# A change to a kernel

A Trainium2 kernel in raw Bass. Each change is traced through the code before it is run; then its result is given, and at the end why.

## The inputs

From the reference program:

~~~python
kernel_name = 'mk_flamingo_gated_d4_seqx_r4_d1a5c8'
~~~

The reference program's inputs, by name, type and shape:

~~~text
x: float32 [2, 1024, 256]
ctx_1024: float32 [2, 64, 256]
fside_BxS2_0: float32 [2, 64]
mask_BxSxS2_ik1: int32 [2, 1024, 64]
g_xattn: float32 [4]
g_ffn: float32 [4]
L0_xattn_Wq: float32 [256, 256]
L0_xattn_Wk: float32 [256, 256]
L0_xattn_Wv: float32 [256, 256]
L0_xattn_Wo: float32 [256, 256]
L0_ffn_Wg: float32 [8, 256]
L0_ffn_W1: float32 [8, 256, 1024]
L0_ffn_b1: float32 [8, 1024]
L0_ffn_W2: float32 [8, 1024, 256]
L0_ffn_b2: float32 [8, 256]
L1_xattn_Wq: float32 [256, 256]
L1_xattn_Wk: float32 [256, 256]
L1_xattn_Wv: float32 [256, 256]
L1_xattn_Wo: float32 [256, 256]
L1_ffn_ln1_w: float32 [256]
L1_ffn_ln2_w: float32 [256]
L1_ffn_Wq: float32 [256, 256]
L1_ffn_bq: float32 [256]
L1_ffn_Wk: float32 [256, 64]
L1_ffn_bk: float32 [64]
L1_ffn_Wv: float32 [256, 64]
L1_ffn_bv: float32 [64]
L1_ffn_qn_w: float32 [16]
L1_ffn_kn_w: float32 [16]
L1_ffn_Wg: float32 [16, 16]
L1_ffn_bg: float32 [16]
L1_ffn_Wo: float32 [256, 256]
L1_ffn_bo: float32 [256]
L1_ffn_Wr: float32 [256, 8]
L1_ffn_br: float32 [8]
L1_ffn_W1: float32 [8, 256, 1024]
L1_ffn_b1: float32 [8, 1024]
L1_ffn_W2: float32 [8, 512, 256]
L1_ffn_b2: float32 [8, 256]
L2_xattn_Wq: float32 [256, 256]
L2_xattn_bq: float32 [256]
L2_xattn_Wk: float32 [256, 256]
L2_xattn_bk: float32 [256]
L2_xattn_Wv: float32 [256, 256]
L2_xattn_bv: float32 [256]
L2_ffn_weight_q: int8 [256, 256]
L2_ffn_weight_scale: float32 [256]
L2_ffn_bias: float32 [256]
L3_xattn_ln_media_w: float32 [256]
L3_xattn_ln_media_b: float32 [256]
L3_xattn_ln_lat_w: float32 [256]
L3_xattn_ln_lat_b: float32 [256]
L3_xattn_Wq: float32 [256, 512]
L3_xattn_Wk: float32 [256, 512]
L3_xattn_Wv: float32 [256, 512]
L3_xattn_Wout: float32 [512, 256]
L3_ffn_gate_w: float32 [16, 256]
L3_ffn_w1: float32 [16, 128, 256]
L3_ffn_w2: float32 [16, 256, 128]
L3_ffn_sfc1: float32 [512, 256]
L3_ffn_sfc2: float32 [512, 256]
L3_ffn_sfc3: float32 [256, 512]
~~~

## The kernel

This version passes the check below. Parts that the changes do not touch are left out, as marked.

~~~python
from contextlib import ExitStack
import numpy as np
import concourse.bass as bass
from concourse import mybir
ALU = mybir.AluOpType
ACT = mybir.ActivationFunctionType
AX = mybir.AxisListType
F32 = mybir.dt.float32
F32R = mybir.dt.float32r
BF16 = mybir.dt.bfloat16
I32 = mybir.dt.int32
U32 = mybir.dt.uint32
I8 = mybir.dt.int8
NT = 16
# ... lines 15 to 21 left out
SML = {}
def _layout(table, items):
    at = 0
    for name, n in items:
        table[name] = (at, n)
        at += n
    return at
NCST = _layout(CST, [
    ("ident", 128), ("hm", 8), ("tri", 128), ("ones", 128), ("rst32", 512), ("rst16", 128),
# ... lines 31 to 48 left out
def attention_units():
# ... lines 50 to 54 left out
    ends = [u for u, (b, j, qc, kt) in enumerate(units) if kt == 4 * qc + 3]
    return units, masked, ends
def build(nc, d, out):
    with ExitStack() as ctx:
# ... lines 59 to 61 left out
        psum = ctx.enter_context(nc.psum_tensor("psum", [128, 8, 512], F32))
# ... lines 63 to 82 left out
        X = view(0, NT, 256)
# ... lines 84 to 106 left out
        ident, ones = cst("ident"), cst("ones")
# ... lines 108 to 114 left out
        s_x, s_bn, s_rs, s_xn = sem("x_tile"), sem("bn_stats"), sem("rstd"), sem("xn_tile")
# ... lines 116 to 139 left out
        def pe_turn(e, r, i, need, src=xn):
# ... lines 141 to 144 left out
            for t in range(2):
                for k in range(2):
                    m = e.transpose(pt[:, t, k, :], src(2 * i + t)[:, 128 * k:128 * k + 128], ident)
            m.then_inc(s_tp, 1)
        def act_turn(e, r, i, cols=None):
# ... lines 150 to 154 left out
            else:
                for k in range(2):
                    m = e.activation(ov[:, :, k, :], pt[:, :, k, :], ACT.Identity, bias=cols[1][:, k:k + 1],
# ... lines 158 to 189 left out
        def dve_begin(e):
            e.wait_ge(s_const, 48)
            e.tensor_copy(idb, ident)
# ... lines 193 to 270 left out
        def act_queries(e, L, c):
# ... lines 272 to 274 left out
            for n in (2 * c, 2 * c + 1):
# ... lines 276 to 278 left out
                if L == 2:
                    e.activation(dst, psum[:, bk, :], ACT.Identity, bias=sml("bqc")[:, o:o + 1]).then_inc(s_q, 1)
# ... lines 281 to 331 left out
        def pe_tr_o(e, L, t):
# ... lines 333 to 337 left out
            for k in range(2):
                m = e.transpose(pt[:, k, :], ON[:, t % 2, 128 * k:128 * k + 128], ident)
# ... lines 340 to 450 left out
        def pe_turn0(e, i):
# ... lines 452 to 455 left out
            elif i >= 6:
                e.wait_ge(s_xt, 8 + i - 1)
            for t in range(2):
                for k in range(2):
                    m = e.transpose(pt[:, t, k, :], xn(2 * i + t)[:, 128 * k:128 * k + 128], ident)
# ... lines 461 to 475 left out
        def pe_xattn0(e):
# ... lines 477 to 485 left out
            for g in range(1, 5):
# ... lines 487 to 489 left out
                for t in range(4 * g - 4, 4 * g):
# ... lines 491 to 495 left out
                    elif t >= 4:
# ... lines 497 to 538 left out
        def pe_xattn(e, L):
            pe_heads(e, L)
            B = 16 * L
            for i in range(NT + 5):
# ... lines 543 to 545 left out
                if 0 <= t < NT:
# ... lines 547 to 549 left out
                    for h in range(2):
# ... lines 551 to 553 left out
                        for q in range(4):
                            m = e.transpose(pt[:, q, :], EXA[:, t % 2, 128 * (4 * h + q):128 * (4 * h + q) + 128], ident)
# ... lines 556 to 717 left out
        f0_OH = [view(f0_w + 64 * i, 8, n) for i, n in enumerate((8, 8, 16))]
        f0_SC = [view(f0_w + 256 + 64 * i, 8, n) for i, n in enumerate((8, 8, 16))]
# ... lines 720 to 778 left out
        def pe_rows(e, x):
            xg = f0_Xg[:, x % 2]
            e.wait_ge(s_rin[x % 2], 32 * (x // 2 + 1))
            for k in range(2):
                if x:
                    e.wait_ge(s_xpd, 3 * (x - 1) + k + 1)
                for a in range(4):
                    m = e.transpose(psum[:, k, 128 * a:128 * a + 128], xg[:, a, 128 * k:128 * k + 128], ident)
# ... lines 787 to 792 left out
            for k in range(2):
                m = e.transpose(p2[:, k, :], xg[0:28, 4, 128 * k:128 * k + 128], ident[0:28, 0:28])
# ... lines 795 to 810 left out
        def pe_down0(e, x):
            e.wait_ge(s_w2d, 2 * x + 2)
            for a in range(5):
# ... lines 814 to 817 left out
                elif a == 1 and x < 7:
                    e.wait_ge(s_xpd, 3 * x + 6)
                elif x:
# ... lines 821 to 1079 left out
        AT_SPREAD = {u + 4: c for c, u in enumerate(ENDS)}
        AT_GATE = {u + (8 if c < 15 else 7): c for c, u in enumerate(ENDS)}
# ... lines 1082 to 1084 left out
        RING1_AT = {s: i for i, s in enumerate(RING1)}
# ... lines 1086 to 1206 left out
        def pe_steps1(e, part):
            PL = psum[:, 0, 0:128].rearrange("p (t e) -> p t e", t=NT)
            for step in ORDER[part]:
# ... lines 1210 to 1212 left out
                elif step[0] == "t":
# ... lines 1214 to 1221 left out
        def pe_ffn1(e):
# ... lines 1223 to 1266 left out
            def turn(j):
# ... lines 1268 to 1270 left out
                for k in range(2):
                    m = e.transpose(psum[:, 0, 128 * k:128 * k + 128], f1_XG[:, j % 2, 128 * k:128 * k + 128], ident)
                m.then_inc(s_bt, 1)
            def up(j):
# ... lines 1275 to 1280 left out
                for c in (1, 0):
                    for f in range(4):
                        for k in range(2):
                            at = 512 * c + 128 * f
                            m = mm(e, psum[:, bk + c, 128 * f:128 * f + 128], f1_WS[:, j % 2, k, at:at + 128],
# ... lines 1286 to 1569 left out
        def pool_ffn1(e):
# ... lines 1571 to 1597 left out
            for u, (b, j, qc, kt) in enumerate(UNITS):
# ... lines 1599 to 1625 left out
        s_qtu, s_qk, s_qm = sem("quant_turned"), sem("quant_kept"), sem("quant_prod")
        s_qsc, s_qbi, s_scp, s_mk = sem("quant_scaled"), sem("quant_biased"), sem("scores_kept"), sem("mask_ready")
        def after2(t):
            return t + 1 + max(t - 3, 0)
        def after8(t):
            return t + 1 + min(t + 4, NT)
        def sp_mid(e):
            e.wait_ge(s_bu, 2 * NB1)
            e.dma_start(m_MI, d["mask"]).then_inc(s_late, 16)
            for t in range(8):
                e.wait_ge(s_gth[t], GTH1[t] + 32)
            e.dma_start(view(oW, 4096), d["w3a"]).then_inc(s_w3, 16)
        def sp_early(e):
            e.dma_start(m_CN, d["ctx"]).then_inc(s_late, 16)
            e.dma_start(view(oA + 1280, 128).bitcast(I32), d["q8"]).then_inc(s_late, 16)
        def dve_early(e, j):
            if j == 2:
                e.wait_ge(s_xb, NT)
                e.wait_ge(s_late, 32)
                settle(e, dve, e.bn_stats(ST[:, 15, :], m_CN))
                e.bn_aggr(MV[:, 15, :], ST[:, 15, :]).then_inc(s_bn, 1)
                e.tensor_copy(m_WB, view(oA + 1280, 2, 64).bitcast(I8)).then_inc(s_wb, 1)
            if j == 3:
                e.tensor_scalar(m_GW, sml("wsb"), TG[:, 6:7], None, ALU.mult)
                e.tensor_scalar(m_GB, sml("q8b"), TG[:, 6:7], None, ALU.mult).then_inc(s_wb, 1)
            if j == 4:
                e.wait_ge(s_rs, 65)
                e.tensor_scalar(m_CN, m_CN, MV[:, 15, 0:1], RS[:, 15:16], ALU.subtract, ALU.mult).then_inc(s_xn, 1)
            if 5 <= j < 5 + NT:
                t = j - 5
                settle(e, dve, e.scalar_tensor_tensor(out=xs(t), in0=xn(t), scalar=TG[:, 5:6], in1=xs(t), op0=ALU.mult,
                                                      op1=ALU.add))
        def dve_combine1(e, t):
            e.wait_ge(s_gth[t % 8], GTH1[t % 8] + 16 * (t // 8 + 1))
            e.scalar_tensor_tensor(out=xs(t), in0=m_G[t], scalar=TG[:, 5:6], in1=xs(t), op0=ALU.mult,
                                   op1=ALU.add).then_inc(s_x, 1)
            e.wait_ge(s_x, 48 + t + 1)
            dve_stats(e, t)
        def act_keys2(e):
            e.wait_ge(s_kb, 3)
            for h in range(8):
                m = e.activation(KB.rearrange("p o b (h l) -> p o b h l", h=8)[:, :, :, h, :],
                                 KC.rearrange("p o (b l) -> p o b l", b=2), ACT.Copy, scale=cst("hm")[:, h:h + 1])
            m.then_inc(s_kb, 1)
        def dve_mid(e):
            for t in range(NT):
                dve_combine1(e, t)
                if t == 1:
                    dve_heads(e, 2)
                if t == 7:
                    e.wait_ge(s_late, 48)
                    e.tensor_scalar(m_AM.rearrange("p t l -> p (t l)"), m_MI, 1.0, NEG, ALU.is_equal,
                                    ALU.mult).then_inc(s_mk, 1)
                if t >= 5 and t % 4 in (1, 2):
                    y = 4 * (t // 4 - 1) + 2 * (t % 4 - 1)
                    dve_norm(e, 65 + 4 * (t // 4), y)
                    dve_norm(e, 65 + 4 * (t // 4), y + 1)
            for t in range(12, NT):
                dve_norm(e, 65 + t - t % 2 + 2, t)
            for i in range(NT + 8):
                t = i
                if t < NT:
                    e.wait_ge(s_scp, t + 1)
                    if t >= 2:
                        e.wait_ge(s_sb, 16 + t - 1)
                    settle(e, dve, e.tensor_reduce(MX[:, t % 2, :], SXA[:, t % 2, :].rearrange("p (h l) -> p h l", h=16),
                                                   AX.X, ALU.max))
                    e.tensor_scalar(MX[:, t % 2, :], MX[:, t % 2, :], NEG * 1e-10, None, ALU.max).then_inc(s_mx, 1)
                t = i - 7
                if 0 <= t < NT:
                    e.wait_ge(s_qbi, t + 1)
# ... lines 1697 to 1702 stand in the diff
                    if t >= 3:
                        e.wait_ge(s_x, 64 + after8(t - 3))
                    e.scalar_tensor_tensor(out=m_V[:, t % 3, :], in0=psum[:, 6, 0:256], scalar=m_XSC[:, t:t + 1],
                                           in1=m_GW, op0=ALU.mult, op1=ALU.mult).then_inc(s_qsc, 1)
                t = i - 3
                if 0 <= t < NT:
                    pv = psum[:, 4, 0:272].rearrange("p (q n) -> p q n", q=8)
                    rc = RC[:, t % 2, :].rearrange("p (q h) -> p q h", h=2)
                    e.wait_ge(s_pv, PVB[2] + t + 1)
                    settle(e, dve, e.reciprocal(rc, pv[:, :, 32:34]))
                    e.tensor_tensor(m_ON[:, t % 2, :].rearrange("p (q h c) -> p q h c", q=8, h=2),
                                    pv[:, :, 0:32].rearrange("p q (h c) -> p q h c", h=2), bc(rc, 3, 16),
                                    ALU.mult).then_inc(s_on, 1)
                    e.wait_ge(s_on, ONB[2] + t + 1)
                    e.scalar_tensor_tensor(out=xs(t), in0=m_ON[:, t % 2, :], scalar=TG[:, 2:3], in1=xs(t), op0=ALU.mult,
                                           op1=ALU.add).then_inc(s_x, 1)
                    e.wait_ge(s_x, 64 + after2(t))
                    dve_stats(e, t)
                t = i - 8
                if 0 <= t < NT:
                    dve_norm(e, 81 + after8(t), t)
                t = i - 4
                if 0 <= t < NT:
                    dve_norm(e, 81 + after2(t), t)
                    e.wait_ge(s_xn, 81 + after2(t))
                    settle(e, dve, e.tensor_reduce(m_AMX[:, t:t + 1], xn(t), AX.X, ALU.max, apply_absolute_value=True))
                    settle(e, dve, e.tensor_scalar(m_XSC[:, t:t + 1], m_AMX[:, t:t + 1], 1e-6, 1.0 / 127, ALU.max, ALU.mult))
                    settle(e, dve, e.reciprocal(m_INV[:, t:t + 1], m_XSC[:, t:t + 1]))
                    if t >= 3:
                        e.wait_ge(s_qh, t - 2)
# ... lines 1733 to 1738 stand in the diff
            for s in range(2):
                e.wait_ge(s_rout[s], ROUT1[s] + 16 * len(range(s, NB1, 2)))
            for t in range(NT):
                if t >= 8:
                    e.wait_ge(s_gth[t % 8], GTH1[t % 8] + 16)
                pool_gather(e, yb1, f1_SLI, t, m_G[t], t % 8)
                if t >= 6 and t % 4 == 2:
                    pool_rstds(e, 65 + t - 2, t - 6, 4)
                if t == 1:
                    e.memset(NMAG, -MAG).then_inc(s_mk, 1)
                    pool_heads(e, 2)
            pool_rstds(e, 65 + 14, 12, 2)
            pool_rstds(e, 65 + 16, 14, 2)
            for i in range(NT + 7):
                t = i
                if t < NT:
                    sv = SXA[:, t % 2, :].rearrange("p (h l) -> p h l", h=16)
                    e.wait_ge(s_mx, 32 + t + 1)
                    e.tensor_tensor(sv, sv, bc(MX[:, t % 2, :], 2, 64), ALU.subtract).then_inc(s_sb, 1)
                t = i - 7
                if 0 <= t < NT:
                    pool_rstd(e, 81 + after8(t), t, 1e-10, 1.0 + 1e-5)
                t = i - 3
                if 0 <= t < NT:
                    pool_rstd(e, 81 + after2(t), t)
                t = i - 6
                if 0 <= t < NT:
                    e.wait_ge(s_qsc, t + 1)
                    e.tensor_tensor(m_V[:, t % 3, :], m_V[:, t % 3, :], m_GB, ALU.add).then_inc(s_qbi, 1)
        def pe_turn6(e, i):
            pt = psum[:, 7, :].rearrange("p (t k q) -> p t k q", t=2, k=2)
            e.wait_ge(s_xn, 81 + after8(2 * i + 1))
            if i:
                e.wait_ge(s_xt, 48 + i)
            for t in range(2):
                for k in range(2):
                    m = e.transpose(pt[:, t, k, :], xn(2 * i + t)[:, 128 * k:128 * k + 128], ident)
            m.then_inc(s_tp, 1)
        def act_turn6(e, i):
            pt = psum[:, 7, :].rearrange("p (t k q) -> p t k q", t=2, k=2)
            ov = XT[:, :, 256 * i:256 * i + 256].rearrange("p k (t q) -> p t k q", t=2)
            e.wait_ge(s_tp, 48 + i + 1)
            for k in range(2):
                m = e.activation(ov[:, :, k, :], pt[:, :, k, :], ACT.Identity, bias=sml("lbc")[:, k:k + 1],
                                 scale=sml("lwc")[:, k:k + 1])
            m.then_inc(s_xt, 1)
        def pe_mid(e):
            pe_heads(e, 2)
            e.wait_ge(s_mk, 2)
            e.wait_ge(s_wb, 2)
            for i in range(NT + 9):
                t = i
                if t < NT:
                    e.wait_ge(s_scp, t) if t else e.wait_ge(s_vp, 3)
                    e.wait_ge(s_q, 16 + 2 * (t // 4) + 2)
                    for k in range(2):
                        mm(e, psum[:, k, :], qT[:, k, 128 * t:128 * t + 128], KB[:, k, t // 8, :], True, False)
                        m = mm(e, psum[:, k, :].rearrange("p (h l) -> p h l", h=8), idb, bc(m_AM[:, t, :], 1, 8), False, True)
                    m.then_inc(s_sc, 1)
                    if t < 3:
                        pe_queries(e, 2, t + 1)
                t = i - 6
                if 0 <= t < NT:
                    e.wait_ge(s_qk, t + 1)
                    e.wait_ge(s_qsc, t) if t else e.wait_ge(s_xt, 48)
                    for k in range(2):
                        m = mm(e, psum[:, 6, 0:256], m_QTT[:, t % 3, k, :], m_WB[:, k, :], k == 0, k == 1)
                    m.then_inc(s_qm, 1)
                t = i - 2
                if 0 <= t < NT:
                    e.wait_ge(s_ex, 32 + t + 1)
                    e.wait_ge(s_ea, 16 + t) if t else e.wait_ge(s_q, 22)
                    for q in range(8):
                        m = e.transpose(psum[:, 2 + q // 4, 128 * (q % 4):128 * (q % 4) + 128],
                                        EXA[:, t % 2, 128 * q:128 * q + 128], ident)
                    m.then_inc(s_te, 1)
                t = i - 3
                if 0 <= t < NT:
                    e.wait_ge(s_ea, 16 + t + 1)
                    e.wait_ge(s_on, ONB[2] + t) if t else e.wait_ge(s_q, 24)
                    for q in range(8):
                        m = mm(e, psum[:, 4, 34 * q:34 * q + 34], EV[:, t % 2, q, :], VP[:, t // 8, q, :], True, True)
                    m.then_inc(s_pv, 1)
                t = i - 5
                if 0 <= t < NT:
                    pb = psum[:, 5, 0:128].bitcast(BF16)
                    e.wait_ge(s_qh, t + 1)
                    if t:
                        e.wait_ge(s_qk, t)
                    for k in range(2):
                        m = e.transpose(pb[:, 128 * k:128 * k + 128], m_QH[:, t % 3, 128 * k:128 * k + 128], idb)
                    m.then_inc(s_qtu, 1)
                if i >= 10 and i % 2 == 0:
                    pe_turn6(e, (i - 10) // 2)
                if i == 17:
# ... lines 1834 to 1841 stand in the diff
            e.wait_ge(s_mk, 2)
            for i in range(NT + 9):
                t = i
                if t < NT:
                    e.wait_ge(s_sc, 32 + t + 1)
                    if t >= 2:
                        e.wait_ge(s_ex, 32 + t - 1)
                    e.activation(SXA[:, t % 2, :], psum[:, 0:2, :].rearrange("p a n -> p (a n)"), ACT.Copy).then_inc(s_scp, 1)
                    if t < 3:
                        act_queries(e, 2, t + 1)
                t = i - 1
                if 0 <= t < NT:
                    e.wait_ge(s_sb, 16 + t + 1)
                    if t >= 2:
                        e.wait_ge(s_te, 32 + t - 1)
                    e.activation(EXA[:, t % 2, :], SXA[:, t % 2, :], ACT.Exp).then_inc(s_ex, 1)
                t = i - 2
                if 0 <= t < NT:
                    e.wait_ge(s_te, 32 + t + 1)
                    if t >= 2:
                        e.wait_ge(s_pv, PVB[2] + t - 1)
                    e.activation(EV[:, t % 2].rearrange("p q n -> p (q n)"), psum[:, 2:4, :].rearrange("p a n -> p (a n)"),
                                 ACT.Copy).then_inc(s_ea, 1)
                t = i - 5
                if 0 <= t < NT:
                    e.wait_ge(s_q1, t + 1)
                    if t >= 3:
                        e.wait_ge(s_qtu, t - 2)
                    e.activation(m_QH[:, t % 3, :], m_Q1[:, t % 3, :], ACT.Identity, bias=NMAG).then_inc(s_qh, 1)
                    e.wait_ge(s_qtu, t + 1)
                    if t >= 3:
                        e.wait_ge(s_qm, t - 2)
                    e.activation(m_QTT[:, t % 3].rearrange("p k n -> p (k n)"), psum[:, 5, 0:128].bitcast(BF16),
                                 ACT.Copy).then_inc(s_qk, 1)
                if i >= 10 and i % 2 == 0:
                    act_turn6(e, (i - 10) // 2)
                if 17 <= i < 23 and STAGES >= 7:
                    act_side3(e, FIRST3[i - 17])
        x3_WQ, x3_WK, x3_WV = view(oW, 2, 512), view(oW + 1024, 2, 512), view(oW + 2048, 2, 512)
        x3_WO, x3_CN, x3_CT = view(oW + 3072, 4, 256), m_CN, view(oCTX, 2, 128)
        x3_K1, x3_K2 = rview(o, 2, 2, 1088), rview(oW + 4096, 2, 2, 1088)
        x3_Q1, x3_Q2 = rview(o + 4352, 3, 2, 512), rview(oAW, 3, 2, 512)
        x3_VF, x3_P, x3_AC = view(o + 7424, 2, 9, 128), view(o + 9728, 4, 2, 512), view(o + 13824, 2, 2, 512)
        x3_MX, x3_M1, x3_NM = view(o + 15872, 4, 2, 3), view(o + 15896, 4, 2), view(o + 15904, 4, 65)
        x3_SM, x3_RC = view(oAW + 3072, 512), view(oAW + 3584, 512)
        x3_OE = [view(oW + 8448 + 1024 * p, 1024) for p in range(3)] + [view(oW + 15360, 1024)]
        s_mi, s_mo, s_lo3 = sem("side_made"), sem("side_kept"), sem("low_parts")
        s_one = sem("ones_rows")
        s_am, s_ar = sem("rough_scores"), sem("rough_maxima")
        s_pa, s_oc = sem("keys_summed"), sem("values_kept")
        s_rc3 = sem("divisors_made")
        FIRST3 = [("k", 0, 0), ("k", 0, 1), ("q", 0, 0), ("v", 0, 0), ("v", 0, 1), ("q", 1, 0), ("k", 0, 2), ("v", 0, 2),
                  ("m", 0, 0)]
        FIRST_BANK3 = (0, 1, 2, 3, 0, 1, 7, 4, 7)
        def side3(G, j):
            n = G // 2
            if j == 3 and G:
                return ("s", G - 1, 0)
            if j == 1 and G + 2 < 16:
                return ("q", G + 2, 0)
            if j in (2, 4, 5) and n + 1 < 8:
                return ("v" if G % 2 else "k", n + 1, (2, 4, 5).index(j))
            if 6 <= j <= 7 and G in (8, 9):
                return ("o", G - 2, j - 6)
            if j == 8 and G + 1 < 16:
                return ("m", G + 1, 0)
            return None
        SIDE3 = FIRST3 + [side3(G, j) for G in range(16) for j in range(9) if side3(G, j)] + [
            ("o", 14, 0), ("s", 15, 0), ("o", 14, 1), ("o", 15, 0), ("o", 15, 1)]
        SIDE3_AT = {s: i for i, s in enumerate(SIDE3)}
        SIDE3_BANK = {s: FIRST_BANK3[i] if i < 9 else 7 for i, s in enumerate(SIDE3)}
        SIDE3_BANK.update({("o", 14, 0): 6, ("s", 15, 0): 0, ("o", 15, 0): 1, ("o", 15, 1): 2})
        SIDE3_WAS = {s: next((x for x in SIDE3[:i][::-1] if SIDE3_BANK[x] == SIDE3_BANK[s]), None) for i, s in enumerate(SIDE3)}
        SIDE3_KEPT = {s: sum({"k": 4, "q": 4, "o": 0}.get(x[0], 1) for x in SIDE3[:i + 1]) for i, s in enumerate(SIDE3)}
        SIDE3_LOW = {s: sum({"k": 2, "q": 2, "m": 1}.get(x[0], 0) for x in SIDE3[:i + 1]) for i, s in enumerate(SIDE3)}
# ... lines 1917 to 1925 left out
        def pe_side3(e, s):
            kind, a, c = s
            bk, was = SIDE3_BANK[s], SIDE3_WAS[s]
            if was is not None:
                if was[0] == "o":
                    e.wait_ge(s_x, 96 + tiles3(was[1], was[2])[1] + 1)
                else:
                    if was[0] in "kqm":
                        e.wait_ge(s_lo3, SIDE3_LOW[was])
                    if was[0] in "vms":
                        e.wait_ge(s_mo, SIDE3_KEPT[was])
            if s == ("o", 14, 0):
                e.wait_ge(s_xt, 61)
            if kind in "kv":
                b, p, rows = a // 4, a % 4, 128 if c < 2 else 64
                src = XT[:, :, 1024 * b + 512 * c:1024 * b + 512 * c + 512] if c < 2 else x3_CT[:, :, 64 * b:64 * b + 64]
# ... lines 1942 to 1945 left out
            elif kind == "v":
# ... lines 1947 to 1950 left out
            elif kind == "q":
# ... lines 1952 to 1955 left out
            elif kind == "m":
                e.wait_ge(s_mx, 48 + a + 1)
                for t in range(4):
                    m = e.transpose(psum[0:65, bk, 128 * t:128 * t + 128], x3_NM[:, t, :], ident)
            elif kind == "s":
                e.wait_ge(s_pa, 8 * a + 8 - (a == 15))
                for x in range(2):
                    m = mm(e, psum[64 * x:64 * x + 64, bk, :], ones[:, 0:64], x3_AC[:, a % 2, x, :], True, a < 15)
                for x in range(2 if a == 15 else 0):
                    m = mm(e, psum[64 * x:64 * x + 64, bk, :], ones[0:64, 0:64], x3_P[0:64, 143 % 4, x, :], False, True)
            else:
                e.wait_ge(s_on, 40 + a + 1 + (c if a == 15 else 0))
                for y, t in enumerate(tiles3(a, c)):
                    for p in range(4):
                        m = mm(e, psum[:, bk, 256 * y:256 * y + 256], x3_OE[p][:, 128 * (t % 8):128 * (t % 8) + 128],
                               x3_WO[:, p, :], p == 0, p == 3)
            m.then_inc(s_mi, 1)
        def act_side3(e, s):
            kind, a, c = s
            if kind == "o":
                return
            bk = SIDE3_BANK[s]
            e.wait_ge(s_mi, SIDE3_AT[s] + 1)
            if kind == "k":
                for x in range(2):
                    e.activation(x3_K1[high3(x), a % 2, x, keys3(c)], psum[high3(x), bk, 0:512 if c < 2 else 64],
                                 ACT.Copy).then_inc(s_mo, 1)
                for x in range(2):
                    e.wait_ge(s_mo, SIDE3_KEPT[s] - 3 + x)
                    e.activation(x3_K1[high3(1 - x), a % 2, x, keys3(c)], x3_K1[high3(x), a % 2, x, keys3(c)],
                                 ACT.Copy).then_inc(s_mo, 1)
            elif kind == "v":
                if c < 2:
                    m = e.activation(x3_VF[:, a % 2, 4 * c:4 * c + 4, :].rearrange("p x n -> p (x n)"), psum[:, bk, :],
                                     ACT.Copy)
                else:
                    m = e.activation(x3_VF[0:64, a % 2, 8, :], psum[0:64, bk, 0:128], ACT.Copy)
                m.then_inc(s_mo, 1)
            elif kind == "q":
                for x in range(2):
                    e.activation(x3_Q1[high3(x), a % 3, x, :], psum[high3(x), bk, :], ACT.Copy).then_inc(s_mo, 1)
                for x in range(2):
                    e.wait_ge(s_mo, SIDE3_KEPT[s] - 3 + x)
                    e.activation(x3_Q2[high3(x), a % 3, x, :], x3_Q1[high3(x), a % 3, x, :], ACT.Copy).then_inc(s_mo, 1)
            elif kind == "m":
                e.activation(x3_Q2[0:64, a % 3, 1, :], psum[0:64, bk, :], ACT.Copy).then_inc(s_mo, 1)
            else:
                if a:
                    e.wait_ge(s_rc3, 4 * a)
                e.activation(x3_SM, psum[:, bk, :], ACT.Copy).then_inc(s_mo, 1)
        def dve_side3(e, s):
            kind, a, c = s
            bk = SIDE3_BANK[s]
            if kind in "kq":
                for x in range(2):
                    r = high3(x)
                    e.wait_ge(s_mo, SIDE3_KEPT[s] - 3 + x)
                    if kind == "k":
                        lo, hi = x3_K2[r, a % 2, x, keys3(c)], x3_K1[r, a % 2, x, keys3(c)]
                    else:
                        lo, hi = x3_Q1[high3(1 - x), a % 3, x, :], x3_Q1[r, a % 3, x, :]
                    e.scalar_tensor_tensor(out=lo, in0=psum[r, bk, 0:64 if (kind, c) == ("k", 2) else 512], scalar=1.0, in1=hi,
                                           op0=ALU.mult, op1=ALU.subtract).then_inc(s_lo3, 1)
            elif kind == "m":
                e.wait_ge(s_mi, SIDE3_AT[s] + 1)
                e.tensor_copy(x3_Q2[64:65, a % 3, 0, :], psum[64:65, bk, :]).then_inc(s_lo3, 1)
            elif kind == "o":
                e.wait_ge(s_mi, SIDE3_AT[s] + 1)
                for y, t in enumerate(tiles3(a, c)):
                    e.scalar_tensor_tensor(out=xs(t), in0=psum[:, bk, 256 * y:256 * y + 256], scalar=TG[:, 3:4], in1=xs(t),
                                           op0=ALU.mult, op1=ALU.add).then_inc(s_x, 1)
# ... lines 2027 to 2032 stand in the diff
            return [0] if j == 8 else [2 * j + 1, 2 * j + 2]
# ... lines 2034 to 2040 stand in the diff
            if at % 17 == 0:
                e.wait_ge(s_lo3, SIDE3_LOW["q", G, 0])
                e.wait_ge(s_mo, SIDE3_KEPT["k", n, 1 if G == 0 else 2])
            if at == 17:
                e.wait_ge(s_ar, 17)
            elif G:
# ... lines 2047 to 2052 stand in the diff
                for t in range(4):
                    for a in range(2):
                        m = mm(e, psum[:, bk, 128 * t + 64 * a:128 * t + 64 * a + 64],
                               x3_Q1[:, G % 3, a, 128 * t:128 * t + 128], x3_K1[:, n % 2, a, 1024:1088], True, True)
            else:
                t, a, c = (i - 1) // 4, (i - 1) // 2 % 2, (i - 1) % 2
                m = mm(e, psum[:, bk, :], x3_Q1[:, G % 3, a, 128 * t:128 * t + 128],
                       x3_K1[:, n % 2, a, 512 * c:512 * c + 512], True, True)
            m.then_inc(s_am, 1)
        def dve_rough3(e, G, i):
            bk, at = rough3(G, i)
            e.wait_ge(s_am, at + 1)
            if i == 0:
                m = e.tensor_reduce(x3_MX[:, :, :, 2], psum[:, bk, :].rearrange("p (t a l) -> p t a l", t=4, a=2), AX.X, ALU.max)
            else:
                t, a, c = (i - 1) // 4, (i - 1) // 2 % 2, (i - 1) % 2
                m = e.tensor_reduce(x3_MX[:, t, a, c:c + 1], psum[:, bk, :], AX.X, ALU.max)
            m.then_inc(s_ar, 1)
        def dve_maxima3(e, G):
            e.wait_ge(s_ar, 17 * G + 17)
            settle(e, dve, e.tensor_reduce(x3_M1, x3_MX, AX.X, ALU.max))
            for a in range(2):
                m = e.tensor_scalar(x3_NM[:, :, 64 * (1 - a)], x3_M1[:, :, a], -1.0, None, ALU.mult)
            m.then_inc(s_mx, 1)
        def pe_scores3(e, G, j):
            n, g, rows = G // 2, 9 * G + j, 128 if j < 8 else 64
            kt = slice(128 * j, 128 * j + rows)
            if g >= 2:
                e.wait_ge(s_ex, 48 + g - 1)
            for a in range(2):
                mm(e, psum[0:rows, 2 * (g % 2) + a, :], x3_K1[:, n % 2, a, kt], x3_Q1[:, G % 3, a, :], True, False)
            if j == 0:
                e.wait_ge(s_mo, SIDE3_KEPT["m", G, 0])
                e.wait_ge(s_lo3, SIDE3_LOW["m", G, 0])
            for a in range(2):
                r = slice(0, 65 if a == 0 else 128)
                m = mm(e, psum[0:rows, 2 * (g % 2) + a, :], x3_K2[r, n % 2, a, kt], x3_Q2[r, G % 3, a, :], False, True)
            m.then_inc(s_sc, 1)
        def values_turn3(j):
            return {3: (0, 1, 2), 6: (3, 4, 5), 8: (6, 7, 8)}.get(j, ())
        def next_turn3(G, j):
            return {2: (0,), 4: (1, 2), 5: (3,)}.get(j, ()) if G == 15 else ()
        def pe_values3(e, G, j):
            n, g, rows = G // 2, 9 * G + j, 128 if j < 8 else 64
            e.wait_ge(s_ex, 48 + g + 1)
            if j == 0 and G:
                e.wait_ge(s_oc, G)
            for a in range(2):
                m = mm(e, psum[64 * a:64 * a + 64, 4, :], x3_VF[0:rows, n % 2, j, 64 * a:64 * a + 64], x3_P[0:rows, g % 4, a, :],
                       j == 0, j == 8)
            m.then_inc(s_pv, 1)
        def act_weigh3(e, G, j):
            g, rows = 9 * G + j, 128 if j < 8 else 64
            e.wait_ge(s_sc, 48 + g + 1)
            if g >= 4:
                e.wait_ge(s_pv, 50 + g - 3)
                e.wait_ge(s_pa, 8 * ((g - 4) // 9) + max((g - 4) % 9, 1))
            bk = 2 * (g % 2)
            e.activation(x3_P[0:rows, g % 4].rearrange("p a n -> p (a n)"),
                         psum[0:rows, bk:bk + 2, :].rearrange("p a n -> p (a n)"), ACT.Exp, scale=0.125).then_inc(s_ex, 1)
        def act_values3(e, G):
            b, p, h = block3(G)
            e.wait_ge(s_pv, 50 + 9 * G + 9)
            e.activation(x3_OE[p][:, 512 * h:512 * h + 512], psum[:, 4, :], ACT.Copy).then_inc(s_oc, 1)
        def quarters3(G, j):
            if G == 15:
                return [0, 1] if j == 3 else [2, 3] if j == 4 else []
            if G % 2:
                return [j - 3] if 3 <= j <= 6 else []
            return [0] if j == 5 else [1, 2] if j == 6 else [3] if j == 7 else []
        def dve_divisors3(e, G, i):
            if i == 0:
                e.wait_ge(s_mo, SIDE3_KEPT["s", G, 0])
                if G:
                    e.wait_ge(s_on, 40 + G)
            e.reciprocal(x3_RC[:, 128 * i:128 * i + 128], x3_SM[:, 128 * i:128 * i + 128]).then_inc(s_rc3, 1)
        def pool_divide3(e, G):
            b, p, h = block3(G)
            e.wait_ge(s_rc3, 4 * G + 4)
            e.wait_ge(s_oc, G + 1)
            ov = x3_OE[p][:, 512 * h:512 * h + 512]
            e.tensor_tensor(ov, ov, x3_RC, ALU.mult).then_inc(s_on, 1)
        def dve_divide3(e, G, c):
            b, p, h = block3(G)
            e.wait_ge(s_rc3, 4 * G + c.stop // 128)
            e.wait_ge(s_oc, G + 1)
            ov = x3_OE[p][:, 512 * h + c.start:512 * h + c.stop]
            e.tensor_tensor(ov, ov, x3_RC[:, c], ALU.mult).then_inc(s_on, 1)
        def pool_sum3(e, G, j):
            g, rows = 9 * G + j, 128 if j < 8 else 64
            ac = x3_AC[0:rows, G % 2]
            e.wait_ge(s_ex, 48 + g + 1)
            if j == 1:
                if G >= 2:
                    e.wait_ge(s_mi, SIDE3_AT["s", G - 2, 0] + 1)
                m = e.tensor_tensor(ac, x3_P[:, (g - 1) % 4], x3_P[:, g % 4], ALU.add)
            else:
                e.wait_ge(s_pa, 8 * G + j - 1)
                m = e.tensor_tensor(ac, ac, x3_P[0:rows, g % 4], ALU.add)
            m.then_inc(s_pa, 1)
        def sp_xattn3(e):
            e.wait_ge(s_xt, 57)
            e.wait_ge(s_x, 96)
            e.dma_start(view(oW + 12288, 3072), d["w3b"][:, 8192:8192 + 3072]).then_inc(s_w3, 16)
            e.wait_ge(s_sc, 48 + 144)
            e.dma_start(view(oW + 4096, 4096), d["w3b"][:, 0:4096]).then_inc(s_wm, 16)
            e.wait_ge(s_x, 112)
            e.dma_start(view(oW + 8192, 4096), d["w3b"][:, 4096:8192]).then_inc(s_wm, 16)
        PL3 = psum[:, 5, 0:256].rearrange("p (t e) -> p t e", t=NT)
        def pe_next3(e, i):
            if i == 1:
                e.wait_ge(s_mo, SIDE3_KEPT["s", 14, 0])
            if i < 8:
                pe_turn(e, 7, i, (s_xn, 113 + 2 * i + 2))
            if i:
                pe_logits(e, 7, 2 * i - 2, PL3, sml("wg3"), 16)
                pe_logits(e, 7, 2 * i - 1, PL3, sml("wg3"), 16)
        def pe_xattn3(e):
            e.wait_ge(s_xn, 65)
            e.wait_ge(s_x, 96)
            for k in range(2):
                m = e.transpose(psum[:, 5, 128 * k:128 * k + 128], x3_CN[:, 128 * k:128 * k + 128], ident)
            m.then_inc(s_tp, 1)
# ... lines 2176 to 2182 stand in the diff
            e.wait_ge(s_mo, SIDE3_KEPT[FIRST3[7]])
            e.wait_ge(s_lo3, SIDE3_LOW[FIRST3[7]])
            e.wait_ge(s_one, 1)
            for G in range(16):
                for j in range(9):
                    pe_scores3(e, G, j)
                    if (G, j) == (15, 8):
                        pe_side3(e, ("o", 14, 0))
                    for v in values_turn3(j):
                        pe_values3(e, G, v)
                    if side3(G, j):
                        pe_side3(e, side3(G, j))
                    if j < 8 and G + 1 < 16:
                        for i in rough_step3(j):
                            pe_rough3(e, G + 1, i)
                    if j == 8 and G + 2 < 16:
                        pe_rough3(e, G + 2, 0)
                    for i in next_turn3(G, j):
                        pe_next3(e, i)
            for s in SIDE3[-4:]:
                pe_side3(e, s)
            for i in range(4, 9):
                pe_next3(e, i)
        def act_xattn3(e):
            e.wait_ge(s_tp, 57)
            for k in range(2):
                m = e.activation(x3_CT[:, k, :], psum[:, 5, 128 * k:128 * k + 128], ACT.Identity,
                                 bias=sml("mbc")[:, k:k + 1], scale=sml("mwc")[:, k:k + 1])
            m.then_inc(s_xt, 1)
            for s in FIRST3[6:]:
                act_side3(e, s)
            for G in range(16):
                for j in range(9):
                    act_weigh3(e, G, j)
                    if j == 8:
                        act_values3(e, G)
                    if side3(G, j):
                        act_side3(e, side3(G, j))
                    for i in next_turn3(G, j):
                        act_turn(e, 7, i)
            act_side3(e, ("s", 15, 0))
            for i in range(4, 8):
                act_turn(e, 7, i)
# ... lines 2226 to 2232 stand in the diff
            dve_maxima3(e, 0)
            dve_side3(e, FIRST3[8])
            dve_rough3(e, 1, 0)
            for G in range(16):
                for j in range(9):
                    if j == 8 and G + 1 < 16:
                        dve_maxima3(e, G + 1)
                    if side3(G, j):
                        dve_side3(e, side3(G, j))
                    if j == 8 and G + 2 < 16:
                        dve_rough3(e, G + 2, 0)
                    if j < 8 and G + 1 < 16:
                        for i in rough_step3(j):
                            dve_rough3(e, G + 1, i)
                    if G:
                        for i in quarters3(G, j):
                            dve_divisors3(e, G - 1, i)
                    if (G, j) == (15, 4):
                        dve_divide3(e, 14, slice(0, 512))
                    if G in (9, 11) and 2 <= j <= 5:
                        dve_norm(e, 113 + 2 * (G - 9) + j - 1, 2 * (G - 9) + j - 2)
            dve_side3(e, ("o", 14, 0))
            for t in range(8, 10):
                dve_norm(e, 113 + t + 1, t)
            for i in range(2):
                dve_divisors3(e, 15, 2 * i)
                dve_divisors3(e, 15, 2 * i + 1)
                dve_divide3(e, 15, slice(256 * i, 256 * i + 256))
            dve_side3(e, ("o", 14, 1))
            dve_side3(e, ("o", 15, 0))
            for t in range(10, 14):
                dve_norm(e, 113 + t + 1, t)
            dve_side3(e, ("o", 15, 1))
        def pool_xattn3(e):
            e.wait_ge(s_x, 96)
            e.wait_ge(s_xt, 57)
            for n in range(2):
                settle(e, pool, e.tensor_scalar(x3_K2[0:64, n, 1, :], bc(ones[0:64, 0], 1, 1088), 0.0, None, ALU.mult))
                settle(e, pool, e.tensor_copy(x3_K2[64:65, n, 0, :], bc(ones[64:65, 0], 1, 1088)))
                settle(e, pool, e.tensor_copy(x3_K2[0:1, n, 1, :], bc(ones[0:1, 0], 1, 1088)))
            e.sem_inc(s_one, 1)
            for G in range(16):
                for j in range(1, 9):
                    if (G, j) == (15, 8):
                        continue
                    pool_sum3(e, G, j)
                    if 1 <= G < 15 and j == 7:
                        pool_divide3(e, G - 1)
                if G in (8, 9):
                    for i in range(2):
                        for t in tiles3(G - 2, i):
                            pool_rstd(e, 113 + t + 1, t)
            for t in range(8, NT, 2):
                pool_rstds(e, 113 + t + 2, t, 2)
        f3_W1, f3_W2 = view(oW + 4096, 16, 2, 128), view(oW + 8192, 16, 256)
        f3_F1, f3_F2, f3_F3 = view(oW + 12288, 2, 512), view(oW + 13312, 2, 512), view(oW + 14336, 4, 256)
        f3_HS = view(o, 4, 2048)
        f3_w = o + 8192
        f3_Lg, f3_W12 = view(f3_w + 3200, NT, 16), view(f3_w + 3456, 2, NT)
        f3_GW = view(oT + 378, 16)
        f3_SLOT, f3_SLI = view(f3_w + 3488, 32), view(f3_w + 3520, 32).bitcast(U32)
        f3_S1 = view(f3_w + 3600, 2, 512)
        f3_q = f3_w + 4624
        f3_XG, f3_XGT, f3_H = view(f3_q, 4, 256), view(f3_q + 1024, 3, 2, 128), view(f3_q + 1792, 2, 128)
        f3_HTT, f3_Y, f3_SGM = view(f3_q + 2048, 2, 128), view(f3_q + 2304, 3, 256), view(f3_q + 3072, 2, 128)
        f3_G = view(oW + 4096, 32, 256)
        s_sg, s_hs = sem("shared_gate"), sem("shared_h")
        GTH3 = (384, 368, 368, 160, 32, 32, 32, 32)
        RIN3, ROUT3 = (336, 320, 16, 16), (208, 192, 16)
# ... lines 2302 to 2323 left out
        def pe_shared_up(e, n, behind=None):
# ... lines 2325 to 2328 left out
            for i, w in enumerate((f3_F1, f3_F2)):
# ... lines 2330 to 2375 left out
        def pe_ffn3(e):
# ... lines 2377 to 2392 left out
            def turn(j):
# ... lines 2394 to 2396 left out
                for k in range(2):
                    m = e.transpose(psum[:, j % 2, 128 * k:128 * k + 128], f3_XG[:, j % 4, 128 * k:128 * k + 128], ident)
# ... lines 2399 to 2407 left out
            def lift(j):
# ... lines 2409 to 2411 left out
                e.transpose(psum[:, 4 + j % 2, 0:128], f3_H[:, j % 2, :], ident).then_inc(s_bl, 1)
# ... lines 2413 to 2621 left out
def constants():
# ... lines 2623 to 2627 left out
    put("ident", np.eye(128))
# ... lines 2629 to 2646 left out
def lay_out(i):
# ... lines 2648 to 2686 left out
    def put(name, v):
        at, n = SML[name]
        s[:, at:at + n] = v
# ... lines 2690 to 2730 left out
~~~

## The check

Each version is built for the chip and then run in the instruction-level simulator with its race detector on. The run must end, and the outputs must be finite and agree with the reference within bounds. A version can fail by a data race, a semaphore race, a deadlock, NaN or inf, wrong values, a read of memory that it has not written, or a refusal by the build. The simulator fills memory that was never written with NaN and refuses most reads of bytes that still belong to an earlier tile.

## Change 1, to the kernel above

~~~diff
--- before.py
+++ after.py
@@ -1697,6 +1697,9 @@
                     e.tensor_tensor(xs(t), m_V[:, t % 3, :], xs(t), ALU.add).then_inc(s_x, 1)
                     e.wait_ge(s_x, 64 + after8(t))
                     dve_stats(e, t)
+                    if i == 21:
+                        for k in ROUGH_TAKEN[i]:
+                            dve_rough3(e, 0, rough_order3(0)[k])
                 t = i - 6
                 if 0 <= t < NT:
                     e.wait_ge(s_qm, t + 1)
@@ -1733,6 +1736,9 @@
                     e.tensor_scalar(m_Q1[:, t % 3, :], xn(t), m_INV[:, t:t + 1], MAG, ALU.mult, ALU.add).then_inc(s_q1, 1)
                 if 18 <= i and STAGES >= 7:
                     dve_side3(e, FIRST3[i - 18])
+                if i > 21:
+                    for k in ROUGH_TAKEN[i]:
+                        dve_rough3(e, 0, rough_order3(0)[k])
         def pool_mid(e):
             pool_rstd(e, 65, 15)
             e.wait_ge(s_bu, 2 * NB1)
@@ -1834,8 +1840,14 @@
                     e.wait_ge(s_w3, 16)
                     e.wait_ge(s_xt, 52)
                     e.wait_ge(s_scp, NT)
+                if i == 20:
+                    for k in ROUGH_EARLY[i]:
+                        pe_rough3(e, 0, rough_order3(0)[k])
                 if 17 <= i < 23 and STAGES >= 7:
                     pe_side3(e, FIRST3[i - 17])
+                if i > 20:
+                    for k in ROUGH_EARLY[i]:
+                        pe_rough3(e, 0, rough_order3(0)[k])
         def act_mid(e):
             act_keys2(e)
             act_heads(e, 2)
@@ -2027,6 +2039,8 @@
                 for t in tiles3(a, c):
                     e.wait_ge(s_x, 96 + t + 1)
                     dve_stats(e, t)
+        ROUGH_EARLY = {20: (0, 1), 21: (2,), 22: (3,), 23: (4, 5), 24: (6, 7)}
+        ROUGH_TAKEN = {21: (0, 1), 22: (2, 3), 23: (4, 5)}
         def rough_order3(G):
             return list(range(17)) if G else [*range(1, 17), 0]
         def rough_step3(j):
@@ -2034,7 +2048,7 @@
         def rough3(G, i):
             k = rough_order3(G).index(i)
             if G == 0:
-                return (5, 6, 2, 3)[k % 4], k
+                return (2, 5, 3, 6)[k % 4], k
             return 5 + (17 * G + k) % 2, 17 * G + k
         def pe_rough3(e, G, i):
             n, (bk, at) = G // 2, rough3(G, i)
@@ -2047,6 +2061,12 @@
                 e.wait_ge(s_ar, at - 1)
             elif at >= 4:
                 e.wait_ge(s_ar, at - 3)
+            elif at == 1:
+                e.wait_ge(s_qk, NT)
+            elif at == 2:
+                e.wait_ge(s_mo, SIDE3_KEPT["v", 0, 0])
+            elif at == 3:
+                e.wait_ge(s_qsc, NT)
             if i == 0:
                 if G == 0:
                     e.wait_ge(s_mo, SIDE3_KEPT["k", 0, 2])
@@ -2176,7 +2196,7 @@
             e.wait_ge(s_xt, 57)
             pe_side3(e, FIRST3[6])
             pe_side3(e, FIRST3[7])
-            for r in rough_order3(0):
+            for r in rough_order3(0)[8:]:
                 pe_rough3(e, 0, r)
             pe_side3(e, FIRST3[8])
             pe_rough3(e, 1, 0)
@@ -2226,7 +2246,7 @@
         def dve_xattn3(e):
             e.wait_ge(s_x, 96)
             e.memset(x3_NM, 0.0)
-            for i, r in enumerate(rough_order3(0)):
+            for i, r in enumerate(rough_order3(0)[6:]):
                 dve_rough3(e, 0, r)
                 if i == 4:
                     dve_side3(e, FIRST3[6])
~~~

### Trace

1. The hunks, in order.
 - dve_mid, after the t = i-7 stats: at i == 21, `dve_rough3` for k = 0, 1. Touches banks 2 and 5, x3_MX, s_am, s_ar.
 - dve_mid, end of trip: for i > 21, k = 2, 3 and then 4, 5.
 - pe_mid: `pe_rough3` k = 0, 1 at i == 20 before the side step; after it k = 2, 3, (4,5), (6,7) at i = 21..24. Touches s_am and banks 2, 5, 3, 6.
 - New tables ROUGH_EARLY and ROUGH_TAKEN.
 - rough3: the G == 0 bank cycle becomes (2, 5, 3, 6).
 - pe_rough3: new waits for at = 1 (s_qk), 2 (s_mo) and 3 (s_qsc).
 - pe_xattn3: the G = 0 loop starts at k = 8.
 - dve_xattn3: it starts at k = 6, and its `i == 4` now means k = 10.

2. Tables. pe_mid runs i = 0..24 and reads keys 20..24. dve_mid runs i = 0..23 and reads keys 21..23. PE issues k = 0..7 and then 8..16; DVE takes 0..5 and then 6..16. Both are complete and in order, and at = k for G = 0, so the s_am and s_ar counts match. Closed.

3. Are the operands ready for k = 0 at PE i = 20? at = 0 waits `s_lo3` for q(0,0), which is 2+2+2 = 6, and `s_mo` for k(0,1), which is 8. All four K1 writes of each key chunk are in those 8. The DVE writes of Q1's other half are in s_lo3 = 6, and DVE itself waited on s_mo 9 and 10, ACT's two reads of bank 2. Columns 0..1023 of K1 suffice for i = 1..16. Bank 2 is therefore also free of q(0,0). Closed by `e.wait_ge(s_lo3, SIDE3_LOW["q", G, 0])`.

4. Can PE stall for ever at i = 20? s_lo3 = 6 comes from DVE i = 20. That trip needs s_qm >= 15 (t = 14), which PE incremented earlier in its own i = 20, and s_qbi >= 14 from Pool i = 19. DVE's q step needs s_mo 9 and 10 from ACT i = 19, after s_mi = 3 from PE i = 19. No cycle. The k = 1 wait, s_qk >= 16, needs ACT i = 20 with s_q1 16 (DVE i = 19) and s_qtu 16 (PE i = 20, earlier in the trip). Closed.

5. Free banks for k = 1..3.
 - Bank 5: the last m_QTT transpose is t = 15, kept at s_qk 16, which is waited for.
 - Bank 3: v(0,0) was issued at PE i = 20. Its KEPT value is 4+4+4+1 = 13, and k = 2 at i = 21 waits for it.
 - Bank 6: the last product is t = 15 at PE i = 21. DVE reads it at i = 21 and raises s_qsc to 16; k = 3 at i = 22 waits for 16.

 All three close on the new waits.

6. Later deadlock test.
 - DVE i = 21 takes k = 0, 1 (s_am 1, 2 from PE i = 20) and then waits s_qm 16 from PE i = 21. PE i = 21 needs s_mo 13 from ACT i = 20.
 - DVE i = 22 takes k = 2, 3. PE i = 22 needs s_xn 81+30 = 111 for pe_turn6(6), from DVE i = 21, and s_qsc 16 from DVE i = 21.
 - DVE i = 23 norms t = 15 to s_xn 113, makes the q(1,0) low parts (s_mo 15 and 16 from ACT i = 22) and takes k = 4, 5. PE i = 23 issues those after s_ar >= 1 and >= 2.
 - PE i = 24 runs pe_turn6(7) after s_xn 113, then k = 6 (s_ar >= 3) and k = 7 (s_ar >= 4).

 No cycle.

7. What follows on PE? k = 5 sits in bank (2, 5, 3, 6)[5 % 4] = 5, 512 columns wide. Its reader is DVE i = 23: `e.tensor_reduce(x3_MX[:, t, a, c:c + 1], psum[:, bk, :], AX.X, ALU.max)`, which raises s_ar to 6. After i = 24 comes pe_xattn3, whose opening lines are printed whole:
 `e.wait_ge(s_xn, 65)`, `e.wait_ge(s_x, 96)`, then `e.transpose(psum[:, 5, 128 * k:128 * k + 128], ...)`.
 These overwrite columns 0..255 of bank 5. Does any wait put them after s_ar = 6?
 - s_x reaches 96 at DVE i = 22 (64 + after8(15) = 64+32), before that reduce.
 - s_xn >= 65 is old. The strongest s_xn wait, 113 in pe_turn6(7), is met by the norm in DVE i = 23, which precedes the rough reads of that trip.
 - k = 6 and k = 7 wait only for s_ar 3 and 4, the latter covering k = 0..3.
 - s_xt >= 55 in pe_turn6(7) comes from ACT i = 22, which does not wait for DVE's k = 5.

 The first PE wait at s_ar 6 is that of k = 9, after the transposes. In the old order every G = 0 rough product came after these transposes and after `e.wait_ge(s_xt, 57)`, so the bank was not yet holding a rough score. The write after read is unordered.

8. How close are they in time? k = 4 and 5 are issued at PE i = 23, and DVE must reduce both at 512 elements each, a PSUM read in 1x mode. PE meanwhile has four short transposes (possibly delayed by ACT's s_xt) and two matmuls. The Trainium skill on PSUM says a TensorE write and a VectorE read on one bank and quadrant at once raise PSUM_COLLISION; in any case the accesses overlap in bytes with no semaphore between them.

9. Remaining places.
 - ACT reads the context transposes from bank 5 after s_tp 57, and PE then waits s_xt 57 before k = 9. Closed.
 - G = 0, k = 16 uses bank 2; rough (1, 0) waits `s_ar` 17 before scores g = 1 write banks 2 and 3. Closed.
 - FIRST3[6] and [7] use banks 7 and 4; the order of DVE's side step at k = 10 needs nothing later from PE than k = 11, and k = 14, the next s_ar >= 11 wait, follows. Closed.
 - x3_MX at o + 15872 is now written in mid. Whether a mid buffer lies there rests on views left out, so that stays open. The memset covers only x3_NM.

10. Weighing: the waits on entry to each early product are sound, and no cycle exists. The fault is on the exit side: the context transpose in bank 5 is issued with no wait for DVE's read of rough product k = 5. It is unordered on every schedule, and the race detector is on. The forecast is a data race on PSUM bank 5 between PE's transpose and DVE's reduce.

Verdict before the run: it fails with a data race (chance of passing: 4 in 100).

### Result

The version failed with a data race.

~~~text
PsumBankConflict: PSUM bank conflict (core 0): PE WRITE(psum) and the earlier DVE READ(psum) both use PSUM bank 5, partitions 0-31, and nothing orders them: the earlier instruction is DVE instruction #1544 and engine PE is only synchronized with DVE instructions through #1540.
Prior Instruction I-20097 : DVE TensorReduce wait:S[rough_scores]>=6 out=[dt.float32@arena_set+48679:[[53200, 128], [1, 1]]] in=[dt.float32@psum_set+2560:[[4096, 128], [1, 512]]] op=AluOpType.max axis=AxisListType.X  update:S[rough_maxima]++1
Current Instruction I-7222 :  PE Matmult wait:S[x_tile]>=96 out=[dt.float32@psum_set+2560:[[4096, 128], [1, 128]]] in=[dt.float32@arena_set+49184:[[53200, 128], [1, 128]], dt.float32@arena_set+15392:[[53200, 128], [1, 128]]] start_tensor_calc=True stop_tensor_calc=True is_transpose=True tile_size=(128, 128) tile_position=(0, 0) 
~~~

## Trying a fix

Step 7 found this fault. The message's PE Matmult is the context transpose with `S[x_tile]>=96`; its DVE TensorReduce, `S[rough_scores]>=6`, #1544, reads product k = 5 in bank 5. PE is ordered only through #1540. The transpose needs a wait for `s_ar` 6, as k = 9 already makes.

~~~diff
--- before.py
+++ after.py
@@ -2189,4 +2189,5 @@
                 pe_logits(e, 7, 2 * i - 1, PL3, sml("wg3"), 16)
         def pe_xattn3(e):
+            e.wait_ge(s_ar, 6)
             e.wait_ge(s_xn, 65)
             e.wait_ge(s_x, 96)
~~~

`s_ar` reaches 6 when the reduce of k = 5 completes in trip 23 of DVE, so both transposes follow the read. That reduce needs only `s_am` 6, raised by PE in its own trip 23, so the wait cannot deadlock. No count changes, and banks 2, 3 and 6 keep their reuse waits. The open risk is the early write of `x3_MX`, whose place may likely overlap a buffer in the left-out views; no conflict there has shown so far. Chance of passing: 87 in 100.

The patched version passed the check.

The run confirms that the wait for `s_ar` 6 orders the transposes and deadlocks nothing; the patched version was not run on a chip. The patch cures the fault. It gives up the overlap of these transposes with the reduce of k = 5. Issuing k = 5 to 7 after `e.wait_ge(s_xt, 57)` would also mend it. "That reduce needs only `s_am` 6" is false: in trip 23 DVE first waits for `s_mo` 15 and 16.

## Why change 1 failed

The rule, from the message and the Trainium skill's PSUM page, is that two engines on one bank and quadrant must be ordered. Before the change every G = 0 rough product came after the context transposes in PE's own order, and `e.wait_ge(s_xt, 57)` put ACT's read of them first as well, so no read of a rough product in bank 5 could meet the transposes. By that page a chip would be harmed too: a collision error and wrong read data if the two overlap in time.

The trace in hindsight. The forecast was right, and step 7 decided it. Step 9 left open whether a mid buffer lies under `x3_MX`, since those views are left out; the patched version keeps these early `x3_MX` writes and passes, so the check finds no fault there. The absence of a deadlock argued in steps 4 and 6 also holds in the patched version, which keeps those waits and adds one.

To carry over. When products are issued earlier than a phase boundary, check the next writer of each PSUM bank they use as well as the previous reader: its waits must cover the last read of the moved product.
